# Transformer block with attention, top-2 mixture of experts and layer norms

A Trainium2 kernel in raw Bass, and a series of changes to it. Each change is traced through the code, then its result is given.

The kernel runs three blocks that hand data on through the DRAM tensors `x1`, `lists` and `y`. The attention block works on 32 pairs of images in 12 steps each, as a four-stage pipeline in which one body serves up to four pairs at once, and it scatters each token's row into expert lists. The expert block makes four trips over two experts each, with operands split into high and low parts and the products summed in PSUM; the last block adds the two expert results to `x1` and normalises. Each engine runs its own instruction stream, and explicit semaphore counts order the streams, with a full and a drained semaphore for each of the two shared `G` banks. Single and double buffers such as `h_twice`, `ys` and `a32` are reused under those counts, including between instructions of one engine.

## The inputs

The reference program's inputs, by name, type and shape:

~~~text
x: float32 [64, 224, 224, 3]
L0_tok_W: float32 [768, 192]
L0_tok_b: float32 [192]
L0_tok_class_token: float32 [192]
L0_tok_pos_emb: float32 [197, 192]
L0_attn_w_attn: float32 [192, 576]
L0_attn_b_attn: float32 [576]
L0_attn_w_proj: float32 [192, 192]
L0_attn_b_proj: float32 [192]
L0_ffn_Wg: float32 [192, 8]
L0_ffn_W1: float32 [8, 192, 1024]
L0_ffn_W2: float32 [8, 512, 192]
~~~

## The kernel

This version passes the check below. Parts that the changes do not touch are left out, as marked.

~~~python
from contextlib import ExitStack
import concourse.bass as bass
from concourse import mybir
F32 = mybir.dt.float32
F32R = mybir.dt.float32r
F16 = mybir.dt.float16
BF16 = mybir.dt.bfloat16
I32 = mybir.dt.int32
U32 = mybir.dt.uint32
ALU = mybir.AluOpType
ACT = mybir.ActivationFunctionType
AX = mybir.AxisListType
P = 128
B, T, C = 64, 197, 192
N = B * T
NH, HD = 12, 16
KT = 768 // P
C2 = C - P
NPAIR = B // 2
TI = T + 1
TP = 2 * TI
T1 = TI - P
STEPS = NH
NSTEP = NPAIR * STEPS
E, K2 = 8, 2
HID = 512
CAP = int(1.2 * N / E)
TILE3 = 3 * P
SEG = -(-CAP // TILE3) * TILE3
NSLOT = E * K2 * SEG
ROW = C + 2
FAR = 1.0e6
EPS = 1e-5
SCALE = HD ** -0.5
VW = HD + 1
HM = HID // P
WCOLS = 2 * 2 * HID + HM * C
NWORDS = 256
TRIES = 5
TILES = [(im, hf, im * TI + hf * P, T1 if hf else P) for im in range(2) for hf in range(2)]
REAL = [T - P if hf else P for _, hf, _, _ in TILES]
PIECES = [
# ... lines 43 to 50 left out
def stages_of(i):
    return tuple(k for k in (1, 2, 3, 4) if 0 <= i - (k - 1) < NPAIR)
def uses(bank, stages, before=None):
    names = [n for _, _, n, _ in PIECES]
    upto = names.index(before) if before else len(names)
    return sum(1 for _, st, _, b in PIECES[:upto] if b == bank and st in stages)
def uses_before(i, bank):
    if isinstance(i, int):
        return sum(uses(bank, stages_of(n)) for n in range(i))
    return i * uses(bank, (1, 3)) + (uses_before(2, bank) - 2 * uses(bank, (1, 3)))
def run_bodies(eng, body):
    for i in range(4):
        body(i, i // 2, i % 2, stages_of(i))
    with eng.Fori(2, NPAIR // 2) as it:
        for par in range(2):
            body(it * 2 + par, it, par, (1, 2, 3, 4))
    for i in range(NPAIR, NPAIR + 3):
        body(i, i // 2, i % 2, stages_of(i))
def wait(eng, sem, value):
    if not (isinstance(value, int) and value <= 0):
        eng.wait_ge(sem, value)
class Words:
    def __init__(self, eng, words):
        self.eng, self.words, self.n = eng, words, 0
    def wait(self, *waits):
        for sem, value in waits:
            wait(self.eng, sem, value)
        self.n += 1
        w = self.words
        self.eng.tensor_tensor(w[:, self.n:self.n + 1], w[:, 0:1], w[:, 0:1], ALU.add)
def is_step(n):
    return not isinstance(n, int) or 0 <= n < NSTEP
class Banks:
    def __init__(self, i, stages, full, drained):
        self.i, self.stages, self.full, self.drained = i, stages, full, drained
        self.bank = {name: b for _, _, name, b in PIECES}
    def pieces(self, step):
        return [name for s, st, name, _ in PIECES if s == step and st in self.stages]
    def count(self, name):
        b = self.bank[name]
        return uses_before(self.i, b) + uses(b, self.stages, name)
    def wait_free(self, eng, name):
        wait(eng, self.drained[self.bank[name]], self.count(name))
    def wait_full(self, eng, name):
        wait(eng, self.full[self.bank[name]], self.count(name) + 1)
    def is_drained(self, name):
        return self.drained[self.bank[name]], self.count(name) + 1
    def wait_drained(self, eng, name):
        wait(eng, *self.is_drained(name))
class Chain:
    def __init__(self, eng, sem, base):
        self.eng, self.sem, self.base, self.n = eng, sem, base, 0
    def mark(self, ins):
        self.n += 1
        return ins.then_inc(self.sem, 1)
    def sync(self):
        wait(self.eng, *self.last())
    def last(self):
        return self.sem, self.base + self.n
def repeat(ap, n):
    s = list(ap.shape)
    return ap.unsqueeze(1).broadcast_to([s[0], n] + s[1:])
def attention_block(nc, d):
    with ExitStack() as ctx:
        def sb(name, shape, dt):
            return ctx.enter_context(nc.sbuf_tensor(name, shape, dt))
        def sem(name):
            return ctx.enter_context(nc.semaphore(name))
# ... lines 119 to 171 left out
        carry = sb("carry", [P, K2 * E], F32)
        dif, ex, den = (sb(n, [P, 4], F32) for n in ("dif", "ex", "den"))
        G = [ctx.enter_context(nc.psum_tensor(f"G{n}", [P, 512], F32)) for n in range(2)]
        PV = ctx.enter_context(nc.psum_tensor("PV", [P, 512], F32))
        MT = ctx.enter_context(nc.psum_tensor("MT", [P, 512], F32))
        S = ctx.enter_context(nc.psum_tensor("S", [P, 2, 512], F32))
        ST = ctx.enter_context(nc.psum_tensor("ST", [P, 2, 512], F32))
        s_w, s_const = sem("weights_loaded"), sem("constants_ready")
        s_whi, s_set = sem("weights_hi"), sem("buffers_set")
        s_blank, s_clear = sem("blank_ready"), sem("dram_cleared")
        full = [sem("general0_full"), sem("general1_full")]
        drained = [sem("general0_drained"), sem("general1_drained")]
        s_x = [sem("x0_loaded"), sem("x1_loaded")]
        s_hi1, s_hi3 = sem("hi_part1"), sem("hi_part3")
        s_htwice, s_ytwice = sem("h_columns_twice"), sem("y_columns_twice")
        s_hb, s_vstep, s_vsplit = sem("h_plus_bias"), sem("v_step"), sem("v_split")
        s_d2, s_d3 = sem("vector_step2"), sem("vector_step3")
        s_s, s_m = sem("scores_full"), sem("max_ready")
        s_mt, s_mrow = sem("max_turned"), sem("max_row_ready")
        s_st, s_exp = sem("turned_scores_full"), sem("exp_ready")
        s_mask, s_phi, s_plo = sem("p_masked"), sem("p_hi_ready"), sem("p_lo_ready")
        s_pv, s_pvt, s_y = sem("pv_full"), sem("pv_taken"), sem("y_ready")
        s_var, s_rstd = sem("variance_ready"), sem("rstd_ready")
        s_dif, s_ex = sem("gate_difference"), sem("gate_exp")
        s_x1, s_slot = sem("x1_ready"), sem("slots_ready")
        s_st1 = [sem("x1_stored0"), sem("x1_stored1")]
        s_sc = [sem("rows_scattered0"), sem("rows_scattered1")]
        loads = [(wtok, "wtok"), (raw, "raw"), (wg0, "wg0"), (wg1, "wg1"), (bqk, "bqk"),
                 (bv, "bv"), (bp, "bp"), (postab, "pos"), (biastab, "bias"), (selb, "sel"),
                 (row2b, "row2"), (ident, "ident"), (masks, "masks"), (iota8, "iota8"),
                 (kbase, "kbase"), (valid, "valid"), (tid, "tid")]
        SETS = 18
        NCLEAR = E * K2 + 5
        READY = 6
        def body_at(i):
            return Banks(i, stages_of(i) if isinstance(i, int) else (1, 2, 3, 4), full, drained)
        block = ctx.enter_context(nc.Block())
        @block.sync
        def _(sp):
            for dst, name in loads:
                sp.dma_start(dst[:], d[name]).then_inc(s_w, 16)
            def body(i, turn, par, stages):
                if 1 in stages:
                    if not isinstance(i, int) or i >= 2:
                        body_at(i - 2).wait_full(sp, "E1")
                    sp.dma_start(x[par][:], d["xt"][i]).then_inc(s_x[par], 16)
                if 3 in stages:
                    p = i - 2
                    sp.wait_ge(s_x1, p + 1)
                    for n, (im, hf, _, _) in enumerate(TILES):
                        sp.dma_start(d["x1"][bass.ds(p * (2 * T) + (im * T + hf * P), REAL[n]), :],
                                     pay[par][0:REAL[n], n, 2:2 + C]).then_inc(s_st1[par], 16)
# ... lines 224 to 227 left out
        def _(pool):
# ... lines 229 to 235 left out
            for n in range(2):
                pool.memset(vs[n][:, :, :, 0, HD:VW], 1.0).then_inc(s_const, 1)
                c = ROW - 1 if n == 0 else 1
                pool.memset(blank[:, n, :, c:c + 1], FAR).then_inc(s_blank, 1)
            def twice(dst, src):
                return pool.tensor_copy(dst[:].rearrange("p t (a b) -> p t a b", a=2),
                                        src[:, :, P:C].unsqueeze(2).broadcast_to([P, 4, 2, C2]))
            def body(i, turn, par, stages):
                g = body_at(i)
                for s in range(STEPS):
                    n = (i - 1) * STEPS + s - 2
                    if s == 2 and 1 in stages:
                        words.wait( g.is_drained("E1"))
                        twice(h_twice, h).then_inc(s_htwice, 1)
                    if s == 4 and 3 in stages:
                        words.wait( (s_y, (i - 1) * 2))
                        twice(y_twice, y32[par]).then_inc(s_ytwice, 1)
                    if (2 in stages or s < 2) and is_step(n):
                        b = s % 2
                        words.wait( (s_exp, n + 1))
                        pool.affine_select(out=p32[b][:, :, 0:P], in_=p32[b][:, :, 0:P],
                                           compare_op=ALU.is_ge, fill=0.0, base=0,
                                           pattern=[[0, 2], [1, P]], channel_multiplier=-1)\
                            .then_inc(s_mask, 1)
                        pool.affine_select(out=p32[b][0:T1, :, TI:TI + T1],
# ... lines 261 to 263 left out
                            .then_inc(s_mask, 1)
                        words.wait( (s_mask, n * 2 + 2), (s_pv, n - 1))
                        pool.tensor_copy(p_hi[b][:], p32[b][:]).then_inc(s_phi, 1)
                    if s < 8 and 4 in stages:
                        p, o = i - 3, 1 - par
                        t, k = s // 2, s % 2
                        if s == 0:
                            words.wait( (s_clear, 16 * NCLEAR), (s_slot, p + 1))
                        first = 2 if k == 0 else 0
                        pool.indirect_dma_start(
                            d["lists"][:, :],
                            bass.IndirectOffsetOnAxis(ap=slot[o][0:REAL[t], t, k:k + 1], axis=0),
                            pay[o][0:REAL[t], t, first:first + ROW], None,
                            bounds_check=NSLOT - 1, oob_is_err=False).then_inc(s_sc[o], 16)
                    if s == 7 and 3 in stages:
                        pool.wait_ge(s_var, i - 1)
                        pool.tensor_tensor(rstd[:], rstd[:], half[:], ALU.pow).then_inc(s_rstd, 1)
                    if s == 7 and 1 in stages:
                        g.wait_drained(pool, "E1")
                        if 3 in stages:
                            g.wait_drained(pool, "PR1")
                        pool.tensor_tensor(hb[par][:], h[:], repeat(bp[:], 4), ALU.add)\
                            .then_inc(s_hb, 1)
                if 1 in stages:
                    words.wait( g.is_drained("V0"), g.is_drained("V1"))
                    part = [vs[par][:, :, :, c, 0:HD].rearrange("p t h e -> p (t h) e")
                            for c in range(3)]
                    v3 = v32[:].rearrange("p t (h e) -> p (t h) e", e=HD)
                    r3 = vrest[:].rearrange("p t (h e) -> p (t h) e", e=HD)
                    pool.tensor_copy(part[0], v3).then_inc(s_vstep, 1)
                    pool.wait_ge(s_vstep, i * 3 + 1)
                    pool.tensor_tensor(r3, v3, part[0], ALU.subtract).then_inc(s_vstep, 1)
                    words.wait( (s_vstep, i * 3 + 2))
                    pool.tensor_copy(part[1], r3).then_inc(s_vstep, 1)
                    pool.wait_ge(s_vstep, i * 3 + 3)
                    pool.tensor_tensor(part[2], r3, part[1], ALU.subtract).then_inc(s_vsplit, 1)
            run_bodies(pool, body)
            for par in range(2):
                pool.wait_ge(s_sc[par], NPAIR // 2 * 8 * 16)
        @block.scalar
        def _(act):
            act.wait_ge(s_blank, 2)
            act.wait_ge(s_set, SETS)
            for e in range(E):
                for k in range(K2):
                    at = (e * K2 + k) * SEG
                    dst = d["lists"][at:at + SEG, :].rearrange("(p a t) c -> p a (t c)", p=P, t=TRIES)
                    src = blank[:, k].rearrange("p t c -> p (t c)")
                    act.dma_start(dst, repeat(src, SEG // P // TRIES)).then_inc(s_clear, 16)
            yd = d["y"].rearrange("(p t) c -> p (t c)", p=P)
            for q in range(4):
                dst = yd[:, q * 49 * C:(q + 1) * 49 * C].rearrange("p (a c) -> p a c", c=7 * C)
                act.dma_start(dst, repeat(zeros[:], 7)).then_inc(s_clear, 16)
            act.dma_start(yd[:, 196 * C:197 * C], zeros[:, 0:C]).then_inc(s_clear, 16)
            act.wait_ge(s_w, 16 * len(loads))
            act.activation(sel[:].rearrange("p a b -> p (a b)"), selb[:], ACT.Copy).then_inc(s_const, 1)
            act.activation(row2[:].rearrange("p a b -> p (a b)"), row2b[:], ACT.Copy)\
                .then_inc(s_const, 1)
            a = 2 * 3 * C
            act.activation(wa_hi[:].rearrange("p a b -> p (a b)"), raw[:, 0:a], ACT.Copy)\
                .then_inc(s_whi, 1)
            act.activation(wp_hi[:].rearrange("p a b -> p (a b)"), raw[:, a:], ACT.Copy)\
                .then_inc(s_whi, 1)
            def hi_pair(g, name, dst, sem_):
                g.wait_full(act, name)
                act.activation(dst, G[g.bank[name]][:, 0:TP], ACT.Copy).then_inc(sem_, 1)
            def body(i, turn, par, stages):
                g = body_at(i)
                for s in range(STEPS):
                    n = (i - 1) * STEPS + s
                    if (2 in stages or s < 1) and is_step(n - 1):
                        act.wait_ge(s_mt, n)
                        act.activation(maxrow[(s - 1) % 2][:], MT[0:2, 0:TI], ACT.Copy)\
                            .then_inc(s_mrow, 1)
                    if (2 in stages or s < 2) and is_step(n - 2):
                        b = s % 2
                        act.wait_ge(s_st, n - 1)
                        wait(act, s_plo, n - 3)
                        act.activation(p32[b][:, :, 0:TI], ST[:, :, 0:TI], ACT.Exp, scale=SCALE)
                        act.activation(p32[b][0:T1, :, TI:TI + T1], ST[0:T1, :, TI:TI + T1],
                                       ACT.Exp, scale=SCALE).then_inc(s_exp, 1)
                    for name in g.pieces(s):
                        src = G[g.bank[name]]
                        if name == "TX0":
                            hi_pair(g, name, h0_hi[:], s_hi1)
                        elif name == "TX1":
                            hi_pair(g, name, h1[:], s_hi1)
                        elif name == "TY0":
                            hi_pair(g, name, y0_hi[:], s_hi3)
                        elif name == "TY1":
                            hi_pair(g, name, y1[:], s_hi3)
                        elif name[:2] == "QK":
                            t = int(name[2:])
                            g.wait_full(act, name)
                            act.activation(qk_hi[t][:], src[:, 0:TP], ACT.Identity,
                                           bias=bqk[:, t:t + 1]).then_inc(s_hi1, 1)
                        elif name[:2] == "SL" and int(name[2:]) % 2 == 0:
# ... lines 361 to 379 left out
        def _(pe):
            pe.wait_ge(s_w, 16 * len(loads))
            pe.wait_ge(s_const, READY)
            def turned(g, name, src, first, width=P):
                g.wait_free(pe, name)
                b = g.bank[name]
                for t, (_, _, col, rows) in enumerate(TILES):
                    mm = pe.transpose(G[b][0:width, col:col + rows],
                                      src[0:rows, t, first:first + width], ident[0:rows, 0:rows])
                mm.then_inc(full[b], 1)
            def five(out, lhs, rhs):
                for n in range(5):
                    mm = pe.matmul(out, lhs[n], rhs[n], start=(n == 0), stop=(n == 4))
                return mm
            def body(i, turn, par, stages):
                g = body_at(i)
                pb = 1 - par
                for s in range(STEPS):
# ... lines 398 to 400 left out
                    if 2 in stages:
# ... lines 402 to 405 left out
                        for hh in range(2):
# ... lines 407 to 412 left out
                            mm = pe.matmul(S[0:T1, hh, 2 * P:2 * P + T1], identb[0:T1, 0:T1],
                                           maskb[0:T1, 0:T1], start=False, stop=True)
                        mm.then_inc(s_s, 1)
                    if (2 in stages or s < 1) and is_step(n - 1):
                        q = (s - 1) % 2
# ... lines 418 to 422 left out
                    if (2 in stages or s < 2) and is_step(n - 2):
# ... lines 424 to 429 left out
                        for hh in range(2):
# ... lines 431 to 436 left out
                            mm = pe.matmul(ST[0:T1, hh, TI:TI + T1], row2[:, hh, 0:T1],
                                           row[:, P:TI], start=False, stop=True)
                        mm.then_inc(s_st, 1)
                    for name in g.pieces(s):
                        b = g.bank[name]
                        if name[0] == "E":
# ... lines 443 to 445 left out
                            for hf in range(2):
                                _, _, col, rows = TILES[2 * int(name[1]) + hf]
                                for k in range(KT):
                                    mm = pe.matmul(G[b][0:rows, hf * C:(hf + 1) * C],
                                                   x[par][:, k, col:col + rows], wtok[:, k, :],
                                                   start=(k == 0), stop=(k == KT - 1))
                            mm.then_inc(full[b], 1)
                        elif name[:2] == "TX":
                            if name == "TX0":
                                g.wait_drained(pe, "E0")
                                g.wait_drained(pe, "E1")
                                turned(g, name, h, 0)
                            else:
                                pe.wait_ge(s_htwice, i + 1)
                                turned(g, name, h_twice, 0)
                        elif name[:2] == "TY":
# ... lines 462 to 560 left out
        def _(dve):
# ... lines 562 to 574 left out
            def rest(src, hi, lo, rows):
                return dve.tensor_tensor(lo[rows], src[rows, 0:TP], hi[rows].bitcast(F32), ALU.subtract)
            def body(i, turn, par, stages):
# ... lines 578 to 582 left out
                for s in range(STEPS):
# ... lines 584 to 591 left out
                    for name in g.pieces(s):
# ... lines 593 to 628 left out
                        elif name[0] == "V":
                            g.wait_full(dve, name)
                            wait(dve, s_vsplit, i)
                            for hf in range(2):
                                t = 2 * int(name[1]) + hf
# ... lines 634 to 638 left out
                        elif name[:2] == "PR":
                            g.wait_full(dve, name)
                            wait(dve, s_hb, i - 1)
                            for hf in range(2):
                                t = 2 * int(name[2]) + hf
# ... lines 644 to 648 left out
                            if name == "PR1":
# ... lines 650 to 653 left out
                                ch.mark(ins)
                                words.wait( ch.last())
                                for t in range(4):
                                    ins = dve.bn_aggr(mv[:, t, :], stats[:, t, :])
# ... lines 658 to 661 left out
                        elif name == "LG":
# ... lines 663 to 665 left out
                            dve.tensor_copy(dst[:, :, 0], lv[:, :, 0])
                            dve.tensor_copy(dst[0:T1, :, 1], lv[0:T1, :, 1]).then_inc(drained[b], 1)
                            words.wait( g.is_drained("LG"))
                            for t in range(4):
                                ins = dve.max(top[:, t, :], logit[:, t, :])
                            ch.mark(ins)
                            words.wait( ch.last())
                            for t in range(4):
                                ins = dve.max_index(topi[:, t, :], top[:, t, :], logit[:, t, :])
# ... lines 675 to 727 left out
                            dve.wait_ge(s_sc[par], (turn - 1) * 8 * 16)
                        dve.wait_ge(s_rstd, p + 1)
                        for t in range(4):
                            ins = dve.tensor_scalar(pb[:, t, 2:2 + C], r[:, t, :], mv[:, t, 0:1],
                                                    rstd[:, t:t + 1], ALU.subtract, ALU.mult)
                        ins.then_inc(s_x1, 1)
                    if (2 in stages or s < 2) and is_step(n - 2):
                        q = s % 2
                        dve.wait_ge(s_phi, n - 1)
                        dve.tensor_tensor(p_lo[q][:], p32[q][:], p_hi[q][:], ALU.subtract)\
                            .then_inc(s_plo, 1)
                    if (2 in stages or s < 3) and is_step(n - 3):
                        s3 = (s - 3) % STEPS
                        im3, j3 = s3 // 6, s3 % 6
                        dve.wait_ge(s_pv, n - 2)
                        if j3 == 0:
                            wait(dve, s_y, (i - 1 if s >= 3 else i - 2) * 2 + im3)
                        for hf, rows in ((0, P), (1, T1)):
                            v = PV[0:rows, hf * P:hf * P + 6 * VW]\
                                .rearrange("p (h c d) -> p h d c", h=2, c=3)
                            ins = dve.tensor_reduce(ys[0:rows, hf, 2 * j3:2 * j3 + 2, :], v, AX.X, ALU.add)
                        ins.then_inc(s_pvt, 1)
                        if j3 == 5:
                            y = y32[1 - par if s >= 3 else par]
                            dve.wait_ge(s_pvt, n - 2)
                            done = (i - 1 if s >= 3 else i - 2) * 2 + (im3 + 1)
                            dve.reciprocal(rden[:], ys[:, :, :, HD]).then_inc(s_d2, 1)
                            dve.wait_ge(s_d2, done)
                            for hf in range(2):
                                ins = dve.tensor_tensor(
                                    y[:, 2 * im3 + hf, :].rearrange("p (h e) -> p h e", e=HD),
                                    ys[:, hf, :, 0:HD],
                                    rden[:, hf].unsqueeze(2).broadcast_to([P, NH, HD]), ALU.mult)
                            ins.then_inc(s_y, 1)
            run_bodies(dve, body)
def expert_block(nc, d):
    CPE = K2 * SEG // TILE3
    NC2 = 2 * CPE
    W1C = 2 * 2 * HID
    with ExitStack() as ctx:
        def sb(name, shape, dt):
            return ctx.enter_context(nc.sbuf_tensor(name, shape, dt))
        def sem(name):
            return ctx.enter_context(nc.semaphore(name))
# ... lines 772 to 790 left out
        XT = [ctx.enter_context(nc.psum_tensor(f"XT{n}", [P, 512], F32)) for n in range(2)]
        UP = [ctx.enter_context(nc.psum_tensor(f"UP{n}", [P, 512], F32)) for n in range(2)]
        GT = [ctx.enter_context(nc.psum_tensor(f"GT{n}", [P, 512], F32)) for n in range(2)]
        Y = [ctx.enter_context(nc.psum_tensor(f"Y{n}", [P, 512], F32)) for n in range(2)]
# ... lines 795 to 804 left out
        def layout(cc):
            return (0, C, C + 1) if cc % CPE < CPE // 2 else (2, 0, 1)
        def weight_piece(j):
            if j < 8:
                w = W1C // 8
                return slice(j * w, (j + 1) * w), (j // 4, slice(j % 4 * w, (j % 4 + 1) * w))
            m = (j - 8) * (HM // 2)
            return slice(W1C + m * C, W1C + (m + HM // 2) * C), slice(m, m + HM // 2)
        def parts(j, e):
            cols, to = weight_piece(j)
            src = raw[e][:, cols]
            if j < 8:
                return src, w1_hi[e][:, to[0], to[1]], w1_lo[e][:, to[0], to[1]]
            return src.rearrange("p (m c) -> p m c", c=C), w2[e][:, to, 0, :], w2[e][:, to, 1, :]
# ... lines 819 to 838 left out
        def _(pool):
# ... lines 840 to 846 left out
            def scatter(it, cc, t):
                n = 3 * cc + t
                words.wait( (s_yout, it * (3 * NC2) + (n + 1)))
                q = 3 * (cc % 2) + t
                pool.indirect_dma_start(
                    d["y"][:, :], bass.IndirectOffsetOnAxis(ap=target[cc % 4][:, t:t + 1], axis=0),
                    yout[q][:], None, bounds_check=K2 * N - 1, oob_is_err=False)\
                    .then_inc(s_out[q], 16)
            def columns_twice(it, cc):
                q, (x0, _, _) = cc % 2, layout(cc)
                words.wait( (s_rows[q], it * (NC2 // 2 * 16) + 16 * (cc // 2 + 1)),
                      (s_xt, it * NC2 + max(cc - 1, 0)))
                pool.tensor_copy(twice[q][:].rearrange("p t (a b) -> p t a b", a=2),
                                 rows[q][:, :, x0 + P:x0 + C].unsqueeze(2).broadcast_to([P, 3, 2, C2]))\
                    .then_inc(s_twice, 1)
            with pool.Fori(0, E // 2) as it:
                columns_twice(it, 0)
                for cc in range(NC2):
                    if cc + 1 < NC2:
                        columns_twice(it, cc + 1)
                    e, j = 1 - cc // CPE, cc % CPE
                    if j == 0:
                        pool.wait_ge(s_raw[e], (it + (1 if e else 2)) * 16)
                    words.wait( (s_ug, it * (4 * NC2) + 4 * cc))
                    src, hi, _ = parts(j, e)
                    pool.tensor_copy(hi, src).then_inc(s_whi, 1)
                    if cc:
                        for t in range(3):
                            scatter(it, cc - 1, t)
                for t in range(3):
                    scatter(it, NC2 - 1, t)
            for q in range(6):
                pool.wait_ge(s_out[q], 16 * (E // 2) * (NC2 // 2))
        @block.tensor
        def _(pe):
            pe.wait_ge(s_id, 16)
            def turn_rows(it, cc):
                x0, _, _ = layout(cc)
                pe.wait_ge(s_rows[cc % 2], it * (NC2 // 2 * 16) + 16 * (cc // 2 + 1))
                for t in range(3):
                    pe.transpose(XT[0][:, t * P:(t + 1) * P], rows[cc % 2][:, t, x0:x0 + P], ident[:])
                pe.wait_ge(s_twice, it * NC2 + (cc + 1))
                for t in range(3):
                    mm = pe.transpose(XT[1][:, t * P:(t + 1) * P], twice[cc % 2][:, t, :], ident[:])
                mm.then_inc(s_xt, 1)
            def first(it, cc, m):
                n, q, e = 4 * cc + m, cc % 2, cc // CPE
# ... lines 894 to 901 left out
                for bank, c in ((GT[m % 2], HID + m * P), (UP[m % 2], m * P)):
                    w = slice(c, c + P)
                    for k, (a, b) in enumerate(((w1_hi[e][:, 0, w], x0_hi[q]), (w1_hi[e][:, 0, w], x0_lo[q]),
                                                (w1_lo[e][:, 0, w], x0_hi[q]), (w1_hi[e][:, 1, w], x1[q]),
                                                (w1_lo[e][:, 1, w], x1[q]))):
                        mm = pe.matmul(bank[:, 0:TILE3], a, b[:], start=(k == 0), stop=(k == 4))
                mm.then_inc(s_ug, 1)
            def second(it, cc, t):
                n, q, e = 3 * cc + t, cc % 2, cc // CPE
                if t == 0:
                    pe.wait_ge(s_alo, it * (4 * NC2) + 4 * (cc + 1))
                if n < 2:
                    pe.wait_ge(s_yout, it * (3 * NC2))
                else:
                    pe.wait_ge(s_yout, it * (3 * NC2) + (n - 1))
                c = slice(t * P, (t + 1) * P)
                y = Y[n % 2]
                for m in range(HM):
                    def wide():
                        return pe.matmul(y[:, 0:2 * C], a_hi[q][:, m, c],
                                         w2[e][:, m].rearrange("p a b -> p (a b)"),
                                         start=(m == 0), stop=(m == HM - 1))
                    if m < HM - 1:
                        wide()
                    pe.matmul(y[:, 0:C], a_lo[q][:, m, c], w2[e][:, m, 0], start=False, stop=False)
                    if m == HM - 1:
                        mm = wide()
                mm.then_inc(s_y, 1)
            with pe.Fori(0, E // 2) as it:
                turn_rows(it, 0)
                for cc in range(NC2):
                    for m in range(HM):
                        first(it, cc, m)
                        if cc and m < 3:
                            second(it, cc - 1, m)
                        if m == 1 and cc + 1 < NC2:
                            turn_rows(it, cc + 1)
                for t in range(3):
                    second(it, NC2 - 1, t)
        @block.scalar
        def _(act):
            def rows_hi(it, cc):
                act.wait_ge(s_xt, it * NC2 + (cc + 1))
                act.activation(x0_hi[cc % 2][:], XT[0][:, 0:TILE3], ACT.Copy).then_inc(s_xhi, 1)
                act.activation(x1[cc % 2][:], XT[1][:, 0:TILE3], ACT.Copy).then_inc(s_xhi, 1)
            def y_lo(it, cc, t):
                n = 3 * cc + t
                act.wait_ge(s_y, it * (3 * NC2) + (n + 1))
                act.activation(ylo[n % 2][:], Y[n % 2][:, C:2 * C], ACT.Copy,
                               scale=wt[cc % 4][:, t:t + 1]).then_inc(s_ylo, 1)
            def hidden_hi(it, cc, m):
                act.wait_ge(s_a, it * (4 * NC2) + (4 * cc + m + 1))
                act.activation(a_hi[cc % 2][:, m], a32[m % 2][:], ACT.Copy).then_inc(s_ahi, 1)
            with act.Fori(0, E // 2) as it:
                rows_hi(it, 0)
                for cc in range(NC2):
                    for m in range(HM):
                        act.wait_ge(s_ug, it * (4 * NC2) + (4 * cc + m + 1))
                        act.activation(gate[m % 2][:], GT[m % 2][:, 0:TILE3], ACT.Silu).then_inc(s_gate, 1)
                        if cc and m < 3:
# ... lines 962 to 970 left out
        def _(dve):
            def split_piece(k, j, e):
                dve.wait_ge(s_whi, k)
                src, hi, lo = parts(j, e)
                dve.tensor_tensor(lo, src, hi.bitcast(F32), ALU.subtract).then_inc(s_wlo, 1)
            for j in range(10):
                split_piece(j + 1, j, 0)
            def rows_lo(it, cc):
                q, (x0, w, to) = cc % 2, layout(cc)
                dve.wait_ge(s_rows[q], it * (NC2 // 2 * 16) + 16 * (cc // 2 + 1))
                if cc >= 4:
                    for t in range(3):
                        dve.wait_ge(s_out[3 * q + t], it * (NC2 // 2 * 16) + 16 * (cc // 2 - 1))
                else:
                    for t in range(3):
                        dve.wait_ge(s_out[3 * q + t], it * (NC2 // 2 * 16))
                dve.tensor_copy(wt[cc % 4][:], rows[q][:, :, w])
                dve.tensor_copy(target[cc % 4][:], rows[q][:, :, to])
                dve.wait_ge(s_xhi, it * (2 * NC2) + (2 * cc + 2))
                dve.tensor_tensor(x0_lo[q][:], XT[0][:, 0:TILE3], x0_hi[q][:].bitcast(F32), ALU.subtract)
                dve.tensor_tensor(x1[q][C2:P, :], XT[1][C2:P, 0:TILE3], x1[q][C2:P, :].bitcast(F32),
                                  ALU.subtract).then_inc(s_split, 1)
            def y_out(it, cc, t):
                n, q = 3 * cc + t, 3 * (cc % 2) + t
                dve.wait_ge(s_ylo, it * (3 * NC2) + (n + 1))
                dve.wait_ge(s_out[q], it * (NC2 // 2 * 16) + 16 * (cc // 2)) if cc >= 2 else \
                    dve.wait_ge(s_out[q], it * (NC2 // 2 * 16))
                dve.scalar_tensor_tensor(out=yout[q][:], in0=Y[n % 2][:, 0:C], scalar=wt[cc % 4][:, t:t + 1],
                                         in1=ylo[n % 2][:], op0=ALU.mult, op1=ALU.add).then_inc(s_yout, 1)
            def hidden_lo(it, cc, m):
                dve.wait_ge(s_ahi, it * (4 * NC2) + (4 * cc + m + 1))
                dve.tensor_tensor(a_lo[cc % 2][:, m], a32[m % 2][:], a_hi[cc % 2][:, m].bitcast(F32),
                                  ALU.subtract).then_inc(s_alo, 1)
            with dve.Fori(0, E // 2) as it:
                rows_lo(it, 0)
                for cc in range(NC2):
                    for m in range(HM):
                        dve.wait_ge(s_alo, it * (4 * NC2) + max(4 * cc + m - 1, 0))
                        dve.wait_ge(s_gate, it * (4 * NC2) + (4 * cc + m + 1))
                        dve.tensor_tensor(a32[m % 2][:], UP[m % 2][:, 0:TILE3], gate[m % 2][:], ALU.mult)\
                            .then_inc(s_a, 1)
                        if cc and m < 3:
                            y_out(it, cc - 1, m)
                        if m:
                            hidden_lo(it, cc, m - 1)
                        if m == 1 and cc + 1 < NC2:
                            rows_lo(it, cc + 1)
                    split_piece(it * 20 + (10 + cc + 1), cc % CPE, 1 - cc // CPE)
                    hidden_lo(it, cc, HM - 1)
                for t in range(3):
                    y_out(it, NC2 - 1, t)
def last_block(nc, d, out):
    TPP = 7
    NCH = N // (P * TPP)
    REST = N - NCH * P * TPP
    with ExitStack() as ctx:
        def sb(name, shape, dt):
            return ctx.enter_context(nc.sbuf_tensor(name, shape, dt))
        def sem(name):
            return ctx.enter_context(nc.semaphore(name))
# ... lines 1031 to 1045 left out
        def views(ap, first):
            return ap[first:first + NCH * P * TPP, :].rearrange("(n p t) c -> n p t c", p=P, t=TPP)
        x_v, y0_v, y1_v, out_v = (views(ap, f) for ap, f in
                                  ((d["x1"], 0), (d["y"], 0), (d["y"], N), (out, 0)))
        def chunks(eng, body):
            for c in range(2):
                body(c, c // 2, c % 2, P, TPP)
            with eng.Fori(1, NCH // 2) as it:
                for par in range(2):
                    body(it * 2 + par, it, par, P, TPP)
            body(NCH, NCH // 2, 0, REST, 1)
        @block.sync
        def _(sp):
            def body(c, turn, par, rows, t):
                wait(sp, s_o, c - 1)
                for dst, v, ap, f in ((a, x_v, d["x1"], 0), (y0, y0_v, d["y"], 0), (y1, y1_v, d["y"], N)):
                    src = v[c] if rows == P else ap[f + N - REST:f + N, :].unsqueeze(1)
                    sp.dma_start(dst[par][0:rows, 0:t, :], src).then_inc(s_in[par], 16)
            chunks(sp, body)
        @block.gpsimd
# ... lines 1066 to 1069 left out
            def body(c, turn, par, rows, t):
                pool.wait_ge(s_in[par], (turn + 1) * 48)
                pool.tensor_tensor(a[par][0:rows, 0:t], a[par][0:rows, 0:t], y0[par][0:rows, 0:t],
                                   ALU.add).then_inc(s_sum, 1)
                if not isinstance(c, int) or c:
                    power(c - 1, 1 - par, P, TPP)
            def power(c, par, rows, t):
                pool.wait_ge(s_var, c + 1)
                pool.tensor_tensor(rstd[par][0:rows, 0:t], rstd[par][0:rows, 0:t], half[0:rows, 0:t],
                                   ALU.pow).then_inc(s_rstd, 1)
# ... lines 1080 to 1082 left out
        def _(dve):
            words = Words(dve, word_v)
            def finish(c, turn, par, rows, t):
                dve.wait_ge(s_rstd, c + 1)
                wait(dve, s_st[par], turn * 16)
                for n in range(t):
                    ins = dve.tensor_scalar(o[par][0:rows, n, :], a[par][0:rows, n, :],
                                            mv[par][0:rows, n, 0:1], rstd[par][0:rows, n:n + 1],
                                            ALU.subtract, ALU.mult)
                ins.then_inc(s_o, 1)
            def body(c, turn, par, rows, t):
                if isinstance(c, int) and c == 0:
                    dve.wait_ge(s_half, 2)
                dve.wait_ge(s_sum, c + 1)
                dve.tensor_tensor(a[par][0:rows, 0:t], a[par][0:rows, 0:t], y1[par][0:rows, 0:t],
                                  ALU.add).then_inc(s_all, 1)
                dve.wait_ge(s_all, c + 1)
                for n in range(t):
                    ins = dve.bn_stats(stats[par][0:rows, n, :], a[par][0:rows, n, :])
                ins.then_inc(s_stat, 1)
                words.wait( (s_stat, c + 1))
                for n in range(t):
                    ins = dve.bn_aggr(mv[par][0:rows, n, :], stats[par][0:rows, n, :])
                ins.then_inc(s_mv, 1)
                dve.wait_ge(s_mv, c + 1)
                dve.tensor_scalar(rstd[par][0:rows, 0:t], mv[par][0:rows, 0:t, 1], EPS, None, ALU.add)\
                    .then_inc(s_var, 1)
                if not isinstance(c, int) or c:
                    finish(c - 1, turn if par else turn - 1, 1 - par, P, TPP)
            chunks(dve, body)
            finish(NCH, NCH // 2, 0, REST, 1)
        @block.scalar
        def _(act):
            def body(c, turn, par, rows, t):
                act.wait_ge(s_o, c + 1)
                dst = out_v[c] if rows == P else out[N - REST:N, :].unsqueeze(1)
                act.dma_start(dst, o[par][0:rows, 0:t, :]).then_inc(s_st[par], 16)
            chunks(act, body)
            act.wait_ge(s_st[0], (NCH // 2 + 1) * 16)
            act.wait_ge(s_st[1], NCH // 2 * 16)
def build(nc, d, out):
    d = dict(d)
    d["x1"] = nc.dram_tensor("x1_tokens", [N, C], F32).ap()
    d["lists"] = nc.dram_tensor("expert_lists", [NSLOT, ROW], F32).ap()
    d["y"] = nc.dram_tensor("expert_results", [K2 * N, C], F32).ap()
    attention_block(nc, d)
    expert_block(nc, d)
    last_block(nc, d, out)
def kernel(x, L0_tok_W, L0_tok_b, L0_tok_class_token, L0_tok_pos_emb, L0_attn_w_attn,
# ... lines 1132 to 1144 left out
    def feature_tiles(w):
        return np.stack([w[:P], np.concatenate([w[P:], w[P:]])], axis=1)
# ... lines 1147 to 1154 left out
    def token_tiles(t):
        full = np.zeros((2 * P, C), f32)
        full[:T] = t
        return full.reshape(2, P, C).transpose(1, 0, 2)
# ... lines 1159 to 1190 left out
    for name, value in ins.items():
        arrays[f"in_{name}"] = np.ascontiguousarray(value)
        d[name] = nc.dram_tensor(f"in_{name}", value.shape, mybir.dt.from_np(value.dtype),
                                 kind="ExternalInput").ap()
    out = nc.dram_tensor("out", [N, C], F32, kind="ExternalOutput").ap()
# ... lines 1196 to 1199 left out
~~~

## The check

Each version is built for the chip and then run in the instruction-level simulator with its race detector on. The run must end, and the outputs must be finite and agree with the reference within bounds. A version can fail by a data race (a PSUM bank conflict among them), a semaphore race, a deadlock, NaN or inf, wrong values, a read of memory that it has not written, or a refusal by the build. The simulator fills memory that was never written with NaN and refuses most reads of bytes that still belong to an earlier tile.

## Change 1, to the kernel above

~~~diff
--- before.py
+++ after.py
@@ -740,8 +740,6 @@
                         s3 = (s - 3) % STEPS
                         im3, j3 = s3 // 6, s3 % 6
                         dve.wait_ge(s_pv, n - 2)
-                        if j3 == 0:
-                            wait(dve, s_y, (i - 1 if s >= 3 else i - 2) * 2 + im3)
                         for hf, rows in ((0, P), (1, T1)):
                             v = PV[0:rows, hf * P:hf * P + 6 * VW]\
                                 .rearrange("p (h c d) -> p h d c", h=2, c=3)
@@ -917,15 +915,10 @@
                 c = slice(t * P, (t + 1) * P)
                 y = Y[n % 2]
                 for m in range(HM):
-                    def wide():
-                        return pe.matmul(y[:, 0:2 * C], a_hi[q][:, m, c],
-                                         w2[e][:, m].rearrange("p a b -> p (a b)"),
-                                         start=(m == 0), stop=(m == HM - 1))
-                    if m < HM - 1:
-                        wide()
-                    pe.matmul(y[:, 0:C], a_lo[q][:, m, c], w2[e][:, m, 0], start=False, stop=False)
-                    if m == HM - 1:
-                        mm = wide()
+                    pe.matmul(y[:, 0:2 * C], a_hi[q][:, m, c], w2[e][:, m].rearrange("p a b -> p (a b)"),
+                              start=(m == 0), stop=False)
+                    mm = pe.matmul(y[:, 0:C], a_lo[q][:, m, c], w2[e][:, m, 0], start=False,
+                                   stop=(m == HM - 1), skip_group_check=True)
                 mm.then_inc(s_y, 1)
             with pe.Fori(0, E // 2) as it:
                 turn_rows(it, 0)
@@ -1005,7 +998,6 @@
                 rows_lo(it, 0)
                 for cc in range(NC2):
                     for m in range(HM):
-                        dve.wait_ge(s_alo, it * (4 * NC2) + max(4 * cc + m - 1, 0))
                         dve.wait_ge(s_gate, it * (4 * NC2) + (4 * cc + m + 1))
                         dve.tensor_tensor(a32[m % 2][:], UP[m % 2][:, 0:TILE3], gate[m % 2][:], ALU.mult)\
                             .then_inc(s_a, 1)
~~~

The change removes Vector's `s_y` wait before the `ys` reductions and its `s_alo` wait before `a32` is written, and makes the narrow matmul last in `second`. Two things are to be checked: whether every earlier read of `ys` and `a32[m % 2]` is ordered before Vector overwrites them, and whether all `2 * C` columns of `Y[n % 2]` hold finished sums when `mm` signals.

Vector's step with `j3 == 5` issues `dve.reciprocal(rden[:], ys[:, :, :, HD])`, waits on `s_d2`, then issues two multiplies that read `ys[:, hf, :, 0:HD]`; the second increments `s_y`. In the first pair this is `s3 = 5`. The next step, `s3 = 6`, has `j3 = 0`, and its `hf = 0` reduction writes `ys[0:rows, 0, 0:2, :]`, which the `hf = 0` multiply reads.

The wait left there is `dve.wait_ge(s_pv, n - 2)`, for 7. Vector's sixth `s_pvt` increment, which hands `PV` back, is printed above the reciprocal, so it reports neither multiply, and `s_d2` reports the reciprocal alone. Queue position is not completion, so the reduction overwrites `ys` unordered against that read. In `expert_block`, `a32[m % 2]` loses its `s_alo` wait too; `build` calls `attention_block` first, so `ys` is met first.

In `second`, the last narrow matmul follows the last wide one. The Trainium skill's page "PSUM — Partial Sum Buffer" states that matmuls complete in program order, so all 384 columns are finished at `mm`. The race on `ys` stands.

Verdict: it fails with a data race.

Result: the version failed with a data race.

~~~text
RaceCondition: Single-core race (core 0)
WRITE(ys) without proper synchronization with prior op READ(ys) which is DVE instruction #74, but this WRITE is only synchronized with DVE instructions through #73.
Prior Instruction I-6266 : DVE TensorTensor wait:S[vector_step2]>=1 out=[dt.float32@y32_0_set:[[768, 128], [1, 192]]] in=[dt.float32@ys_set:[[408, 128], [17, 12], [1, 16]], dt.float32@rden_set:[[24, 128], [1, 12], [0, 16]]] op=AluOpType.mult 
Current Instruction I-6277 : DVE TensorReduce wait:S[pv_full]>=7 out=[dt.float32@ys_set:[[408, 128], [1, 34]]] in=[dt.float32@PV_set:[[512, 128], [51, 2], [1, 17], [17, 3]]] op=AluOpType.add axis=AxisListType.X 
~~~

## Change 2, to the kernel above

~~~diff
--- before.py
+++ after.py
@@ -324,6 +324,9 @@
                 .then_inc(s_whi, 1)
             act.activation(wp_hi[:].rearrange("p a b -> p (a b)"), raw[:, a:], ACT.Copy)\
                 .then_inc(s_whi, 1)
+            def twice(dst, src):
+                return act.activation(dst[:].rearrange("p t (a b) -> p t a b", a=2),
+                                      src[:, :, P:C].unsqueeze(2).broadcast_to([P, 4, 2, C2]), ACT.Copy)
             def hi_pair(g, name, dst, sem_):
                 g.wait_full(act, name)
                 act.activation(dst, G[g.bank[name]][:, 0:TP], ACT.Copy).then_inc(sem_, 1)
@@ -342,6 +345,9 @@
                         act.activation(p32[b][:, :, 0:TI], ST[:, :, 0:TI], ACT.Exp, scale=SCALE)
                         act.activation(p32[b][0:T1, :, TI:TI + T1], ST[0:T1, :, TI:TI + T1],
                                        ACT.Exp, scale=SCALE).then_inc(s_exp, 1)
+                    if s == 2 and 1 in stages:
+                        g.wait_drained(act, "E1")
+                        twice(h_twice, h).then_inc(s_htwice, 1)
                     for name in g.pieces(s):
                         src = G[g.bank[name]]
                         if name == "TX0":
~~~

The change adds a `twice` helper to the Scalar engine and calls it at step 2 to fill `h_twice` and increment `s_htwice`, leaving Pool's own call in place. Two things are to be checked: whether `s_htwice` reaches `i + 1` only once `h_twice` is complete for pair `i`, and whether all writes of `h_twice` are ordered against each other and against the `TX1` transposes.

Pool's step 2 still runs `twice(h_twice, h).then_inc(s_htwice, 1)`, and Scalar's step 2 now runs the same line. Each pair therefore adds two to `s_htwice`: 64 increments over 32 pairs. Tensor asks for `pe.wait_ge(s_htwice, i + 1)` before `TX1`. For pair 0 that is 1, met by whichever engine finishes first; for pair 1 it is 2, already met by pair 0's two increments. The count does not show that `h_twice` is complete for pair `i`.

`h_twice` is one buffer, and both calls write all of it, 4 by 128 columns on 128 partitions. Pool's write stands behind `words.wait( g.is_drained("E1"))` and Scalar's behind `g.wait_drained(act, "E1")`, which take the same semaphore and value. One drain of `E1` releases both, and neither wait counts the other engine's copy.

So in pair 0 Pool's write and Scalar's write of `h_twice` are unordered, a write against a write. The two copies carry equal values, but the doubled count also lets the `TX1` transposes of pair 1 read `h_twice` while it is rewritten; the pair 0 writes collide before that.

Verdict: it fails with a data race.

Result: the version failed with a data race.

~~~text
RaceCondition: Single-core race (core 0)
WRITE(h_twice) without proper synchronization with prior op WRITE(h_twice) which is Activation instruction #26, but this WRITE is only synchronized with Activation instructions through #25.
Prior Instruction I-1325 : ACT Activation wait:S[general1_drained]>=1 out=[dt.float32@h_twice_set:[[512, 128], [1, 512]]] in=[dt.float32@h_set+128:[[768, 128], [192, 4], [0, 2], [1, 64]], 0, 1, 0] func=ActivationFunctionType.Copy  update:S[h_columns_twice]++1
Current Instruction I-217 :  PL TensorCopy out=[dt.float32@h_twice_set:[[512, 128], [1, 512]]] in=[dt.float32@h_set+128:[[768, 128], [192, 4], [0, 2], [1, 64]]]  update:S[h_columns_twice]++1
~~~

## Change 3, to the kernel above

~~~diff
--- before.py
+++ after.py
@@ -917,15 +917,10 @@
                 c = slice(t * P, (t + 1) * P)
                 y = Y[n % 2]
                 for m in range(HM):
-                    def wide():
-                        return pe.matmul(y[:, 0:2 * C], a_hi[q][:, m, c],
-                                         w2[e][:, m].rearrange("p a b -> p (a b)"),
-                                         start=(m == 0), stop=(m == HM - 1))
-                    if m < HM - 1:
-                        wide()
-                    pe.matmul(y[:, 0:C], a_lo[q][:, m, c], w2[e][:, m, 0], start=False, stop=False)
-                    if m == HM - 1:
-                        mm = wide()
+                    pe.matmul(y[:, 0:2 * C], a_hi[q][:, m, c], w2[e][:, m].rearrange("p a b -> p (a b)"),
+                              start=(m == 0), stop=False)
+                    mm = pe.matmul(y[:, 0:C], a_lo[q][:, m, c], w2[e][:, m, 0], start=False,
+                                   stop=(m == HM - 1), skip_group_check=True)
                 mm.then_inc(s_y, 1)
             with pe.Fori(0, E // 2) as it:
                 turn_rows(it, 0)
@@ -1005,7 +1000,6 @@
                 rows_lo(it, 0)
                 for cc in range(NC2):
                     for m in range(HM):
-                        dve.wait_ge(s_alo, it * (4 * NC2) + max(4 * cc + m - 1, 0))
                         dve.wait_ge(s_gate, it * (4 * NC2) + (4 * cc + m + 1))
                         dve.tensor_tensor(a32[m % 2][:], UP[m % 2][:, 0:TILE3], gate[m % 2][:], ALU.mult)\
                             .then_inc(s_a, 1)
~~~

The change issues the wide matmul before the narrow one for every `m` in `second`, with `stop` only on the last narrow one, and removes Vector's `s_alo` wait before `a32` is written. Two things are to be checked: whether columns `C:2 * C` of `Y[n % 2]` are complete and readable when `s_y` is incremented, and whether all reads of `a32[m % 2]` precede its next write.

`HM` is 4, so `second` issues four wide matmuls over columns `0:384` and four narrow ones over `0:192`. The wide one at `m = 0` starts all 384 columns, and the narrow one at `m = 3` comes last and carries `s_y`. The Trainium skill's page "PSUM — Partial Sum Buffer" states that matmuls complete in program order and that the last-in-group flag has no observable effect on hardware. When `y_lo` reads columns `C:2 * C`, their four terms are in.

`a32` has two buffers. In chunk `cc = 0`, Vector writes `a32[0]` at `m = 0`; at `m = 1` it writes `a32[1]`, then `hidden_lo(it, cc, 0)` reads `a32[0]`; at `m = 2` it writes `a32[0]` again. `hidden_lo` waits for `s_ahi`, so Scalar's read of `a32[0]` is over by then.

The read in `hidden_lo` itself is reported through `s_alo`. In front of the `m = 2` write stands the `s_gate` wait for 3, which counts Scalar's `Silu` results after `s_ug`. `second` waits for `s_alo` at 4, in the next chunk. Issue order on Vector is not completion, so the write of `a32[0]` races with that read.

Verdict: it fails with a data race.

Result: the version failed with a data race.

~~~text
RaceCondition: Single-core race (core 0)
WRITE(a32_0) without proper synchronization with prior op READ(a32_0) which is DVE instruction #4468, but this WRITE is only synchronized with DVE instructions through #4466.
Prior Instruction I-11616 : DVE TensorTensor wait:S[hidden_hi]>=R[DVE_tmp_11607] out=[dt.float32r@a_lo0_set:[[1536, 128], [1, 384]]] in=[dt.float32@a32_0_set:[[384, 128], [1, 384]], dt.float32@a_hi0_set:[[1536, 128], [1, 384]]] op=AluOpType.subtract  update:S[hidden_split]++1
Current Instruction I-11631 : DVE TensorTensor wait:S[gate_ready]>=R[DVE_tmp_11628] out=[dt.float32@a32_0_set:[[384, 128], [1, 384]]] in=[dt.float32@UP0_set:[[512, 128], [1, 384]], dt.float32@gate0_set:[[384, 128], [1, 384]]] op=AluOpType.mult  update:S[hidden_ready]++1
~~~
